# Gated cross-attention block with quantised convolutional feed-forward over eight batches

A Trainium2 kernel in raw Bass, and a series of changes to it. Each change is traced through the code, then its result is given.

The kernel runs two passes, `attention_pass` and `mlp_pass`, joined by `context_dram`; every engine has its own instruction stream, and semaphore counts order the streams. In the attention pass each of the 8 batches is cut into 32 units, two per head and four per pair of heads, and one unit's scores fill one half of the PSUM tensor `scores`. Per unit the tensor engine makes scores, transposes and projections, the vector engine makes row maxima, reciprocals and most low parts of split operands, the scalar engine makes exponentials and the high parts, and the GPSIMD engine normalises. `TASKS` places the 28 projection tasks of a batch in unit and part slots; each passes through `project`, `high_part` and `low_part`, counted by `task_done`, `task_high` and `task_low`. `Batch.upto` turns a position inside a batch into a running count, and the sync engine moves data by DMA, including the copies that fill the other 64 partitions of each head's `kHH`.

## The inputs

The reference program's inputs, by name, type and shape:

~~~text
x: float32 [8, 512, 512]
ctx_1024: float32 [8, 512, 512]
g_xattn: float32 [1]
g_ffn: float32 [1]
L0_xattn_Wq: float32 [1024, 512]
L0_xattn_bq: float32 [1024]
L0_xattn_Wk: float32 [1024, 512]
L0_xattn_bk: float32 [1024]
L0_xattn_Wv: float32 [1024, 512]
L0_xattn_bv: float32 [1024]
L0_xattn_Wo: float32 [512, 1024]
L0_ffn_w1: float32 [2048, 512]
L0_ffn_conv_w: float32 [2048, 1, 3]
L0_ffn_conv_b: float32 [2048]
L0_ffn_w2: float32 [512, 2048]
~~~

## The kernel

This version passes the check below. Parts that the changes do not touch are left out, as marked.

~~~python
from contextlib import ExitStack
import concourse.bass as bass
from concourse import mybir
P = 128
ALU = mybir.AluOpType
ACT = mybir.ActivationFunctionType
F32 = mybir.dt.float32
F32R = mybir.dt.float32r
BF16 = mybir.dt.bfloat16
AX_X = mybir.AxisListType.X
NB, S, D = 8, 512, 512
H, DK = 16, 64
HD = H * DK
F = 2048
DC = D // P
TC = S // P
NP = H // 2
FC = F // P
LN_EPS = 1e-5
QUANT_EPS = 1e-5
ROUND = 1.5 * 2.0**23
UNITS = 2 * H
TASKS = []
for _p in range(NP):
    TASKS.append((4 * _p, 1, "K", (_p + 1) % NP, (_p + 1) // NP))
    TASKS.append((4 * _p + 2, 1, "Q", (_p + 1) % NP, (_p + 1) // NP))
    TASKS.append((4 * _p + 3, 1, "V", (_p + 2) % NP, (_p + 2) // NP))
TASKS += [(27, 0, "X", 0, 1), (28, 0, "X", 1, 1), (29, 0, "X", 2, 1), (29, 1, "X", 3, 1)]
TASKS.sort(key=lambda t: t[:2])
FIRST_TASKS = [t for t in TASKS if t[4] == 1]
NFIRST, NTASKS = len(FIRST_TASKS), len(TASKS)
class Batch:
    def __init__(self, b, first=False, last=False):
        self.b, self.first, self.last = b, first, last
    def upto(self, per_batch, n):
        return self.b * per_batch + n
def wait(eng, sem, value):
    if isinstance(value, int) and value <= 0:
        return
    eng.wait_ge(sem, value)
def wait_apart(eng, sem, value):
    eng.wait_ge(sem, value)
    eng.nop(nofuse=True)
def over_batches(eng, body):
    body(Batch(0, first=True))
    with eng.Fori(1, NB - 1) as b:
        body(Batch(b))
    body(Batch(NB - 1, last=True))
def attention_pass(nc, x, ctx_t, wq_t, wk_t, wv_t, bq, bk, bv, ident_dram, context_dram):
    with ExitStack() as stack:
        def sb(name, shape, dt):
            return stack.enter_context(nc.sbuf_tensor(name, shape, dt))
        def sem(name):
            return stack.enter_context(nc.semaphore(name))
        scores = stack.enter_context(nc.psum_tensor("scores", [P, 2, 2, S], F32))
        turned = stack.enter_context(nc.psum_tensor("turned", [P, 2, TC, P], F32))
        proj = stack.enter_context(nc.psum_tensor("proj", [P, S], F32))
        out_acc = stack.enter_context(nc.psum_tensor("out_acc", [P, S], F32))
# ... lines 59 to 81 left out
        stage_in = [sem("stage_in0"), sem("stage_in1")]
        weight_high, weight_low = sem("weight_high"), sem("weight_low")
        x_in = sem("x_in")
        ct_in = [sem("ct_in0"), sem("ct_in1")]
        ct_high, ct_low = sem("ct_high"), sem("ct_low")
        stats_done, var_done, rstd_done, xn_done = sem("stats_done"), sem("var_done"), sem("rstd_done"), sem("xn_done")
        mean_done = sem("mean_done")
        task_done, task_high, task_low = sem("task_done"), sem("task_high"), sem("task_low")
        k_copied = [sem("k_copied0"), sem("k_copied1")]
        scores_done, max_done, exp_done = sem("scores_done"), sem("max_done"), sem("exp_done")
        inv_done, probs_done = sem("inv_done"), sem("probs_done")
        turned_done, pt_high, pt_low = sem("turned_done"), sem("pt_high"), sem("pt_low")
        pv_done, low_rows_done, context_done = sem("pv_done"), sem("low_rows_done"), sem("context_done")
        stored = [sem("stored0"), sem("stored1")]
        order = [(w, c) for w in ("v", "k", "q") for c in range(DC)]
        arrived = {"v": DC, "k": 2 * DC, "q": 3 * DC}
        w_dram = {"q": wq_t, "k": wk_t, "v": wv_t}
        w_scale = {"q": float(DK) ** -0.5, "k": 1.0, "v": 1.0}
        def scores_first(u):
            return u % 4 == 2
        def task_count(bt, n):
            return bt.upto(NTASKS, NFIRST + n + 1)
        def tasks_of(bt, u, part):
            return [(n, t[2], t[3], t[4]) for n, t in enumerate(TASKS)
                    if t[0] == u and t[1] == part and not (bt.last and t[4])]
        def done_tasks(bt, kind, which):
            for n, t in enumerate(TASKS):
                if t[2:4] == (kind, which):
                    if t[4] == 0:
                        return task_count(bt, n)
                    if bt.first:
                        return FIRST_TASKS.index(t) + 1
                    return bt.upto(NTASKS, NFIRST + n + 1 - NTASKS)
        def pt_half(pt, u):
            half = u % 2
            return pt[:, :, half * 2 * P:(half + 1) * 2 * P].rearrange("p c (q k) -> p c q k", q=2)
        def v_part(which, part):
            t = 2 * (which % 2)
            return vHL[:, which // 2 % 2, t:t + 2, :, part, :]
        def free_v(eng, bt, which, ahead):
            if bt is not None:
                wait(eng, pv_done, bt.upto(H, ahead * H + 4 * (which // 2) - 4))
        def free_pair(eng, bt, which, ahead):
            if bt is not None:
                wait(eng, scores_done, bt.upto(UNITS, ahead * UNITS + 4 * (which - 1)))
        block = stack.enter_context(nc.Block())
        @block.sync
        def _(sp):
# ... lines 130 to 133 left out
            sp.dma_start(bv_sb[:], bv).then_inc(consts_in, 16)
            for i, (w, c) in enumerate(order):
                wait(sp, weight_low, i - 1)
                stage = probs[:, i % 2].rearrange("p a s -> p (a s)")
# ... lines 138 to 140 left out
            for c in (2, 3):
                wait(sp, ct_low, c - 1)
                sp.dma_start(ct_raw[:, c % 2], ctx_t[0, c * P:(c + 1) * P, :]).then_inc(ct_in[c % 2], 16)
            def copy_k(bt, count, pair, ahead):
                sp.wait_ge(task_high, count)
                a = pair % 2
                sp.dma_start(kHH[64:128, a, 0].bitcast(F32), kHH[0:64, a, 0].bitcast(F32)).then_inc(k_copied[a], 16)
                sp.dma_start(kHH[0:64, a, 1].bitcast(F32), kHH[64:128, a, 1].bitcast(F32)).then_inc(k_copied[a], 16)
            copy_k(None, [t[2] for t in FIRST_TASKS].index("K") + 1, 0, 0)
            def body(bt):
                for u in range(UNITS):
                    if not bt.last:
                        if u == 2:
                            sp.wait_ge(task_done, done_tasks(bt, "X", TC - 1))
                            sp.dma_start(x_sb[:], x[bt.b + 1].rearrange("(t p) d -> p t d", p=P)).then_inc(x_in, 16)
                        if u in (4, 5):
                            sp.wait_ge(ct_low, bt.upto(DC, u - 1))
                            sp.dma_start(ct_raw[:, u % 2], ctx_t[bt.b + 1, (u - 4) * P:(u - 3) * P, :]).then_inc(ct_in[u % 2], 16)
                        if u == 25:
                            for c in (2, 3):
                                sp.wait_ge(ct_low, bt.upto(DC, DC + c - 1))
                                sp.dma_start(ct_raw[:, c % 2], ctx_t[bt.b + 1, c * P:(c + 1) * P, :]).then_inc(ct_in[c % 2], 16)
                    for n, kind, which, ahead in tasks_of(bt, u, 0) + tasks_of(bt, u, 1):
                        if kind == "K":
                            copy_k(bt, task_count(bt, n), which, ahead)
                    if u % 4 == 1 and not (bt.first and u == 1):
                        store(bt, u // 4 - 1)
                if bt.last:
                    store(bt, NP - 1)
            def store(bt, pair):
                sp.wait_ge(context_done, bt.upto(H, 2 * pair + 2))
                row = bt.b * NP + pair
                sp.dma_start(context_dram[row], context[:, pair % 2]).then_inc(stored[pair % 2], 16)
# ... lines 174 to 177 left out
        def _(pool):
            pool.memset(minus_half[:], -0.5).then_inc(half_set, 1)
            pool.wait_ge(half_set, 1)
            def inverse_deviation(n):
                pool.wait_ge(var_done, n + 1)
                pool.tensor_tensor(rstd[:], var_eps[:], minus_half[:], ALU.pow).then_inc(rstd_done, 1)
            def context_low(base, c):
                pool.wait_ge(ct_high, base + c + 1)
                pool.tensor_tensor(ctL[:, c], ct_raw[:, c % 2], ctH[:, c].bitcast(F32), ALU.subtract).then_inc(ct_low, 1)
            def normalise(bt, u):
                for q in range(2):
                    if q == 0:
                        wait_apart(pool, inv_done, bt.upto(UNITS, u + 1))
                    tile = probs[:, u % 2, q]
                    pool.tensor_scalar(tile, tile, inv_sum[:, u % 2, q:q + 1], 1.0, ALU.mult, ALU.mult).then_inc(probs_done, 1)
# ... lines 193 to 195 left out
            def body(bt):
                for u in range(UNITS):
                    normalise(bt, u)
                    if not bt.last:
                        if u == 14:
                            inverse_deviation(bt.b + 1)
                        if u in (24, 25):
                            for c in (2 * (u - 24), 2 * (u - 24) + 1):
                                context_low(bt.b * DC + DC, c)
            over_batches(pool, body)
        @block.scalar
        def _(act):
            def copy_scaled(out, in_, scale):
                return act.activation(out, in_, ACT.Copy, scale=scale)
            def context_high(base, c, count):
                act.wait_ge(ct_in[c % 2], base * 8 + 16 * (c // 2 + 1))
                if count is not None:
                    act.wait_ge(task_done, count)
                act.copy(ctH[:, c], ct_raw[:, c % 2]).then_inc(ct_high, 1)
            def high_part(bt, count, kind, which, ahead):
                act.wait_ge(task_done, count)
                if kind == "X":
                    dst = xnH[:, :, which * P:(which + 1) * P]
                    act.copy(dst, proj[:].rearrange("p (c q) -> p c q", c=DC)).then_inc(task_high, 1)
                elif kind == "V":
                    free_v(act, bt, which, ahead)
                    act.copy(v_part(which, 0), proj[:].rearrange("p (t h d) -> p t h d", t=2, h=4)).then_inc(task_high, 1)
                else:
                    free_pair(act, bt, which, ahead)
                    dst, bias = (qHL, bq8) if kind == "Q" else (kHH, bk_sb)
                    a = which % 2
                    act.activation(dst[0:64, a, 0], proj[0:64], ACT.Identity, bias=bias[0:64, which:which + 1])
                    act.activation(dst[64:128, a, 1], proj[64:128], ACT.Identity, bias=bias[64:128, which:which + 1]).then_inc(task_high, 1)
            act.wait_ge(consts_in, 64)
            act.mul(bq8[:], bq_sb[:], w_scale["q"]).then_inc(bias_scaled, 1)
            for c in (0, 1):
                context_high(0, c, None)
            for i, (w, c) in enumerate(order):
                act.wait_ge(stage_in[i % 2], 16 * (i // 2 + 1))
                copy_scaled(weights[w][0][:, c], probs[:, i % 2].rearrange("p a s -> p (a s)"), w_scale[w]).then_inc(weight_high, 1)
            for c in (2, 3):
                context_high(0, c, None)
            act.wait_ge(bias_scaled, 1)
            for n, t in enumerate(FIRST_TASKS):
                high_part(None, n + 1, t[2], t[3], 0)
            def exponentials(bt, u):
                act.wait_ge(max_done, bt.upto(UNITS, u + 1))
                wait(act, turned_done, bt.upto(UNITS, u - 1))
                wait(act, inv_done, bt.upto(UNITS, u - 1))
                for q in range(2):
                    act.activation(probs[:, u % 2, q], scores[:, u % 2, q], ACT.Exp, bias=neg_max[:, u % 2, q:q + 1],
                                   accum_out=row_sum[:, u % 2, q:q + 1]).then_inc(exp_done, 1)
            def turned_high(bt, u):
                act.wait_ge(turned_done, bt.upto(UNITS, u + 1))
                if u % 2 == 0:
                    wait(act, pv_done, bt.upto(H, u // 2))
                act.copy(pt_half(ptH, u), turned[:].rearrange("p q c k -> p c q k")).then_inc(pt_high, 1)
            def upper_rows(bt, h):
                act.wait_ge(pv_done, bt.upto(H, h + 1))
                wait(act, context_done, bt.upto(H, h))
                act.copy(low_rows[:], out_acc[64:128]).then_inc(low_rows_done, 1)
            exponentials(Batch(0), 0)
            def body(bt):
                for u in range(UNITS):
                    if u % 2 == 1 and not (bt.first and u == 1):
                        upper_rows(bt, u // 2 - 1)
                    if not (bt.first and u == 0):
                        turned_high(bt, u - 1)
                    for n, kind, which, ahead in tasks_of(bt, u, 0):
                        high_part(bt, task_count(bt, n), kind, which, ahead)
                    for n, kind, which, ahead in tasks_of(bt, u, 1):
                        high_part(bt, task_count(bt, n), kind, which, ahead)
                    if not (bt.last and u == UNITS - 1):
                        exponentials(bt, u + 1)
                    if u in (24, 25) and not bt.last:
                        last_reader = next(n for n, t in enumerate(TASKS) if t[2:] == ("K", NP - 1, 0))
                        for c in (2 * (u - 24), 2 * (u - 24) + 1):
                            context_high(bt.b * DC + DC, c, task_count(bt, last_reader))
                if bt.last:
                    turned_high(bt, UNITS - 1)
                    upper_rows(bt, H - 1)
            over_batches(act, body)
        @block.vector
        def _(dve):
            def layer_norm_stats(n):
                dve.wait_ge(x_in, n * 16 + 16)
                for t in range(TC):
                    ins = dve.bn_stats(stats[:, t], x_sb[:, t])
                ins.then_inc(stats_done, 1)
                wait_apart(dve, stats_done, n + 1)
                for t in range(TC):
                    ins = dve.bn_aggr(mean_var[:, t], stats[:, t])
                ins.then_inc(mean_done, 1)
                dve.wait_ge(mean_done, n + 1)
                dve.tensor_scalar(var_eps[:], mean_var[:, :, 1], LN_EPS, None, ALU.add).then_inc(var_done, 1)
            def layer_norm(n):
                dve.wait_ge(rstd_done, n + 1)
                for t in range(TC):
                    dve.tensor_scalar(x_sb[:, t], x_sb[:, t], mean_var[:, t, 0:1], rstd[:, t:t + 1],
                                      ALU.subtract, ALU.mult).then_inc(xn_done, 1)
            def low_part(bt, count, kind, which, ahead):
                dve.wait_ge(task_high, count)
                if kind == "X":
                    cols = slice(which * P, (which + 1) * P)
                    dve.tensor_tensor(xnL[:, :, cols], proj[:].rearrange("p (c q) -> p c q", c=DC), xnH[:, :, cols].bitcast(F32),
                                      ALU.subtract).then_inc(task_low, 1)
                elif kind == "V":
                    for t in range(2):
                        src = proj[:, t * 4 * DK:(t + 1) * 4 * DK].rearrange("p (h d) -> p h d", h=4)
                        ins = dve.tensor_tensor(v_part(which, 1)[:, t], src, v_part(which, 0)[:, t].bitcast(F32), ALU.subtract)
                    ins.then_inc(task_low, 1)
                else:
                    a, p = which % 2, slice(which, which + 1)
                    lo, hi = slice(0, 64), slice(64, 128)
                    src, bias = (qHL, bq8) if kind == "Q" else (kHH, bk_sb)
                    dst = (qHL[hi, a, 0], qHL[lo, a, 1]) if kind == "Q" else (kL[lo, a], kL[hi, a])
                    for head, rows in ((0, lo), (1, hi)):
                        ins = dve.scalar_tensor_tensor(dst[head], proj[rows], bias[rows, p], src[rows, a, head].bitcast(F32),
                                                       ALU.add, ALU.subtract)
                    ins.then_inc(task_low, 1)
            layer_norm_stats(0)
            for i, (w, c) in enumerate(order):
                dve.wait_ge(weight_high, i + 1)
                dve.scalar_tensor_tensor(weights[w][1][:, c], probs[:, i % 2].rearrange("p a s -> p (a s)"), w_scale[w],
                                         weights[w][0][:, c].bitcast(F32), ALU.mult, ALU.subtract).then_inc(weight_low, 1)
                if i == 0:
                    layer_norm(0)
            for n, t in enumerate(FIRST_TASKS):
                low_part(None, n + 1, t[2], t[3], 0)
            def row_max(bt, u):
                dve.wait_ge(scores_done, bt.upto(UNITS, u + 1))
                wait(dve, exp_done, bt.upto(2 * UNITS, 2 * u - 2))
                dve.tensor_reduce(neg_max[:, u % 2], scores[:, u % 2], AX_X, ALU.max, negate=True).then_inc(max_done, 1)
            def inverse_sum(bt, u):
                dve.wait_ge(exp_done, bt.upto(2 * UNITS, 2 * u + 2))
                wait(dve, probs_done, bt.upto(2 * UNITS, 2 * u - 2))
                dve.reciprocal(inv_sum[:, u % 2], row_sum[:, u % 2]).then_inc(inv_done, 1)
            def turned_low(bt, u):
                dve.wait_ge(pt_high, bt.upto(UNITS, u + 1))
                dve.tensor_tensor(pt_half(ptL, u), turned[:].rearrange("p q c k -> p c q k"), pt_half(ptH, u).bitcast(F32),
                                  ALU.subtract).then_inc(pt_low, 1)
            def add_context(bt, h):
                dve.wait_ge(low_rows_done, bt.upto(H, h + 1))
                if h % 2 == 0:
                    wait(dve, stored[h // 2 % 2], bt.upto(16 * NP // 2, 16 * (h // 4)))
                rows = slice(64 * (h % 2), 64 * (h % 2) + 64)
                dve.scalar_tensor_tensor(context[rows, h // 2 % 2], out_acc[0:64], bv_sb[:, h % H:h % H + 1], low_rows[:],
                                         ALU.add, ALU.add).then_inc(context_done, 1)
            row_max(Batch(0), 0)
            def body(bt):
                for u in range(UNITS):
                    inverse_sum(bt, u)
                    if scores_first(u):
                        row_max(bt, u + 1)
                    if not (bt.first and u == 0):
                        turned_low(bt, u - 1)
                    for n, kind, which, ahead in tasks_of(bt, u, 0):
                        low_part(bt, task_count(bt, n), kind, which, ahead)
                    if not scores_first(u) and not (bt.last and u == UNITS - 1):
                        row_max(bt, u + 1)
                    for n, kind, which, ahead in tasks_of(bt, u, 1):
                        low_part(bt, task_count(bt, n), kind, which, ahead)
                    if u % 2 == 1 and not (bt.first and u == 1):
                        add_context(bt, u // 2 - 1)
                    if not bt.last and u == 10:
                        layer_norm_stats(bt.b + 1)
                    if not bt.last and u == 16:
                        layer_norm(bt.b + 1)
                if bt.last:
                    turned_low(bt, UNITS - 1)
                    add_context(bt, H - 1)
            over_batches(dve, body)
        @block.tensor
        def _(pe):
            def terms(high_low_a, high_low_b):
                (aH, aL), (bH, bL) = high_low_a, high_low_b
                return (aH, bH), (aL, bH), (aH, bL)
            def project(bt, count, kind, which, ahead):
                wait(pe, task_high, count - 1)
                wait(pe, task_low, count - 1)
                if kind == "X":
                    pe.wait_ge(xn_done, which + 1 if bt is None else bt.upto(TC, TC + which + 1))
                    for c in range(DC):
                        mm = pe.transpose(proj[:, c * P:(c + 1) * P], x_sb[:, which, c * P:(c + 1) * P], ident[:])
                elif kind == "V":
                    if ahead or bt is None:
                        pe.wait_ge(ct_low, DC if bt is None else bt.upto(DC, 2 * DC))
                    v = which // 2
                    for i in range(2):
                        t = 2 * (which % 2) + i
                        out = proj[:, i * 4 * DK:(i + 1) * 4 * DK]
                        n = 0
                        for c in range(DC):
                            for a, b in terms((ctH, ctL), weights["v"]):
                                mm = pe.matmul(out, a[:, c, t * P:(t + 1) * P], b[:, c, v * 4 * DK:(v + 1) * 4 * DK],
                                               start=(n == 0), stop=(n == 3 * DC - 1))
                                n += 1
                else:
                    n = 0
                    for c in range(DC):
                        for a, b in terms(weights[kind.lower()], (xnH, xnL) if kind == "Q" else (ctH, ctL)):
                            mm = pe.matmul(proj[:], a[:, c, which * P:(which + 1) * P], b[:, c], start=(n == 0), stop=(n == 3 * DC - 1))
                            n += 1
                mm.then_inc(task_done, 1)
            pe.wait_ge(consts_in, 64)
            for n, t in enumerate(FIRST_TASKS):
                if t[2] in "VKQ":
                    pe.wait_ge(weight_low, arrived[t[2].lower()])
                project(None, n + 1, t[2], t[3], 0)
            def score(bt, u):
                h = u // 2
                head, a = h % 2, h // 2 % 2
                wait(pe, exp_done, bt.upto(2 * UNITS, 2 * u - 2))
                if u % 4 == 0:
                    pe.wait_ge(task_low, task_upto(bt, "Q", h // 2))
                    pe.wait_ge(k_copied[a], bt.upto(32 * NP // 2, 32 * (h // 4 + 1)))
                rows = slice(64 * head, 64 * head + 64)
                for q in range(2):
                    cols = slice((2 * (u % 2) + q) * P, (2 * (u % 2) + q + 1) * P)
                    out = scores[:, u % 2, q]
                    pe.matmul(out, qHL[:, a, head, cols], kHH[:, a, head], start=True, stop=False)
                    mm = pe.matmul(out, qHL[rows, a, head, cols], kL[rows, a], start=False, stop=True)
                mm.then_inc(scores_done, 1)
            def task_upto(bt, kind, which):
                n = next(n for n, t in enumerate(TASKS) if t[2:4] == (kind, which % NP))
                return task_count(bt, n) if which == NP else done_tasks(bt, kind, which)
            def turn(bt, u):
                pe.wait_ge(probs_done, bt.upto(2 * UNITS, 2 * u + 2))
                wait(pe, pt_high, bt.upto(UNITS, u))
                wait(pe, pt_low, bt.upto(UNITS, u))
                for q in range(2):
                    for c in range(TC):
                        mm = pe.transpose(turned[:, q, c], probs[:, u % 2, q, c * P:(c + 1) * P], ident[:])
                mm.then_inc(turned_done, 1)
            def weigh(bt, h):
                pe.wait_ge(pt_high, bt.upto(UNITS, 2 * h + 2))
                pe.wait_ge(pt_low, bt.upto(UNITS, 2 * h + 2))
                if h % 4 == 0:
                    pe.wait_ge(task_low, done_tasks(bt, "V", 2 * (h // 4) + 1))
                wait(pe, context_done, bt.upto(H, h))
                for c in range(TC):
                    v = vHL[:, h // 4 % 2, c, h % 4].rearrange("p a d -> p (a d)")
                    pe.matmul(out_acc[:], v, ptH[:, c], start=(c == 0), stop=False)
                    mm = pe.matmul(out_acc[:], v, ptL[:, c], start=False, stop=(c == TC - 1))
                mm.then_inc(pv_done, 1)
            score(Batch(0, first=True), 0)
            def body(bt):
                for u in range(UNITS):
                    if u % 2 == 1 and not (bt.first and u == 1):
                        weigh(bt, u // 2 - 1)
                    if scores_first(u):
                        score(bt, u + 1)
                    if not (bt.first and u == 0):
                        turn(bt, u - 1)
                    for n, kind, which, ahead in tasks_of(bt, u, 0):
                        project(bt, task_count(bt, n), kind, which, ahead)
                    if not scores_first(u) and not (bt.last and u == UNITS - 1):
                        score(bt, u + 1)
                    for n, kind, which, ahead in tasks_of(bt, u, 1):
                        project(bt, task_count(bt, n), kind, which, ahead)
                if bt.last:
                    turn(bt, UNITS - 1)
                    weigh(bt, H - 1)
            over_batches(pe, body)
def mlp_pass(nc, x, context_dram, wo_t, w1_t, w2_t, conv_w, conv_b, g_xattn, g_ffn, ident_dram, ident16_dram, out):
    with ExitStack() as stack:
        def sb(name, shape, dt):
            return stack.enter_context(nc.sbuf_tensor(name, shape, dt))
        def sem(name):
            return stack.enter_context(nc.semaphore(name))
        down_acc = stack.enter_context(nc.psum_tensor("down_acc", [P, TC, D], F32))
        wo_acc = stack.enter_context(nc.psum_tensor("wo_acc", [P, D], F32))
        up_acc = stack.enter_context(nc.psum_tensor("up_acc", [P, 2, S], F32))
        misc = stack.enter_context(nc.psum_tensor("misc", [P, S], F32))
        woH, woL = sb("woH", [P, NP, D], F32R), sb("woL", [P, NP, D], F32R)
        w1q, w2q = sb("w1q", [P, DC, F], BF16), sb("w2q", [P, FC, D], BF16)
# ... lines 472 to 510 left out
        WO_AFTER = {9: 0, 11: 1, 13: 2, 15: 3}
        block = stack.enter_context(nc.Block())
        def over_batches2(eng, body):
            body(Batch(0, first=True), 0)
            with eng.Fori(0, (NB - 2) // 2) as two:
                body(Batch(two * 2 + 1), 1)
                body(Batch(two * 2 + 2), 0)
            body(Batch(NB - 1, last=True), 1)
        @block.sync
        def _(sp):
            def load_context(n, c):
                wait(sp, c_low, n * NP + c - 1)
                sp.dma_start(c_raw[:, c % 2], context_dram[n * NP + c]).then_inc(c_in[c % 2], 16)
# ... lines 524 to 540 left out
            def body(bt, par):
                if not bt.last:
                    for c in range(2):
                        load_context(bt.b + 1, c)
                    wait(sp, stored[1 - par], store_count(bt, par, 1 - par))
                    sp.dma_start(x1[:, 1 - par], x[bt.b + 1].rearrange("(t p) d -> p t d", p=P)).then_inc(x_in[1 - par], 16)
                    for c in range(2, NP):
                        load_context(bt.b + 1, c)
                for t in range(TC):
                    sp.wait_ge(out_done, bt.upto(TC, t + 1))
                    rows = out[bt.b].rearrange("(t p) d -> t p d", p=P)
                    sp.dma_start(rows[t], x1[:, par, t]).then_inc(stored[par], 16)
            def store_count(bt, par, of):
                return bt.upto(8 * TC, 8 * TC if par == 1 else 0)
            over_batches2(sp, body)
            for a in range(2):
                sp.wait_ge(stored[a], 16 * TC * NB // 2)
        @block.gpsimd
        def _(pool):
# ... lines 560 to 563 left out
            def context_low(n, c):
                pool.wait_ge(c_high, n * NP + c + 1)
                pool.tensor_tensor(cL[:, c], c_raw[:, c % 2], cH[:, c].bitcast(F32), ALU.subtract).then_inc(c_low, 1)
            def inverse_deviation(n):
                pool.wait_ge(var_done, n + 1)
                pool.tensor_tensor(rstd[:], var_eps[:], minus_half[:], ALU.pow).then_inc(rstd_done, 1)
# ... lines 570 to 572 left out
            def add_left_tap(bt, f):
                pool.wait_ge(products_done, bt.upto(FC, f + 1))
                pool.tensor_tensor(conv[:, f % 2], conv[:, f % 2], left_tap[:, f % 2], ALU.add).then_inc(left_added, 1)
            def body(bt, par):
                for f in range(FC):
                    add_left_tap(bt, f)
                    if f < NP and not bt.last:
                        context_low(bt.b + 1, f)
                if not bt.last:
                    inverse_deviation(bt.b + 1)
                pool.wait_ge(down_quant_done, bt.upto(1, 1))
                for f in range(1, FC, 2):
                    pool.tensor_tensor(act_out[:, f], act_out[:, f], down_quant[:], ALU.mult).then_inc(scaled_odd, 1)
            over_batches2(pool, body)
        @block.scalar
        def _(act):
# ... lines 589 to 593 left out
            def context_high(n, c, count):
                act.wait_ge(c_in[c % 2], 64 * n + 16 * (c // 2 + 1))
                wait(act, wo_done, count)
                act.copy(cH[:, c], c_raw[:, c % 2]).then_inc(c_high, 1)
            def copy_xqT(n, par, t):
                act.wait_ge(xqT_turned, n * TC + t + 1)
                cols = misc[:].bitcast(BF16)[:, 0:D].rearrange("p (c q) -> p c q", c=DC)
                act.copy(xqT[:, par, :, t * P:(t + 1) * P], cols).then_inc(xqT_done, 1)
            def copy_up_scale(n):
                act.wait_ge(up_spread, n + 1)
                wait(act, hidden_done, n * FC)
                act.copy(up_scale[:], misc[:]).then_inc(up_scale_done, 1)
# ... lines 606 to 616 left out
            def silu(bt, f):
                act.wait_ge(conv_done, bt.upto(FC, f + 1))
                if f == 0 and bt.first:
                    act.wait_ge(w_free, 2)
                if f == 0:
                    wait(act, act_q_done, bt.upto(FC, 0))
                act.activation(act_out[:, f], conv[:, f % 2], ACT.Silu).then_inc(act_done, 1)
            def body(bt, par):
                for f in range(FC):
                    if f >= 2:
                        silu(bt, f - 2)
                    tap_products(bt, f)
                    if f < NP and not bt.last:
                        context_high(bt.b + 1, f, bt.upto(TC, TC))
                silu(bt, FC - 2)
                silu(bt, FC - 1)
                act.wait_ge(down_spread, bt.upto(1, 1))
                wait(act, scaled_even, bt.upto(FC // 2, 0))
                wait(act, scaled_odd, bt.upto(FC // 2, 0))
                act.copy(down_quant[:], misc[:]).then_inc(down_quant_done, 1)
                if not bt.last:
                    for t in range(TC):
                        copy_xqT(bt.b + 1, 1 - par, t)
                    copy_up_scale(bt.b + 1)
            over_batches2(act, body)
        @block.vector
        def _(dve):
            class Chain:
                def __init__(self, before):
                    self.before, self.n = before, 0
                def then(self, ins, apart=False):
                    self.n += 1
                    ins.then_inc(dve_step, 1)
                    (wait_apart if apart else wait)(dve, dve_step, self.before + self.n)
            stage = act_out[:].rearrange("p c s -> p (c s)")
            def add_attention(n, par, t):
# ... lines 653 to 656 left out
                dve.wait_ge(x1_done, n * TC + t + 1)
                return dve.bn_stats(stats[:, t], x1[:, par, t])
            def variances(chain, n, last_stats):
                chain.then(last_stats, apart=True)
                for t in range(TC):
                    ins = dve.bn_aggr(mean_var[:, t], stats[:, t])
                chain.then(ins)
                dve.tensor_scalar(var_eps[:], mean_var[:, :, 1], LN_EPS, None, ALU.add).then_inc(var_done, 1)
            def quantise_tile(chain, n, par, t):
# ... lines 666 to 668 left out
                chain.then(dve.tensor_scalar(tile, x1[:, par, t], mean_var[:, t, 0:1], rstd[:, col], ALU.subtract, ALU.mult))
                chain.then(dve.tensor_reduce(up_max[:, col], tile, AX_X, ALU.max, apply_absolute_value=True))
                chain.then(dve.tensor_scalar(up_step[:, col], up_max[:, col], QUANT_EPS, 1 / 127, ALU.max, ALU.mult))
                chain.then(dve.reciprocal(up_inv[:, col], up_step[:, col]))
# ... lines 673 to 685 left out
            def quantise_weight(i, wq):
                dve.wait_ge(w_in, 32 + 16 * i)
                head.then(dve.tensor_reduce(part_sum[:, i], stage.rearrange("p (a b) -> p a b", a=32), AX_X, ALU.add, apply_absolute_value=True))
                dve.tensor_reduce(abs_sum[:, i:i + 1], part_sum[:, i], AX_X, ALU.add).then_inc(w_summed, 1)
                dve.wait_ge(w_total, i + 1)
# ... lines 691 to 703 left out
            HEAD = head.n
            OWN, AHEAD = 4, 2 + TC * 5
# ... lines 706 to 711 left out
            def add_right_tap(bt, f):
                dve.wait_ge(left_added, bt.upto(FC, f + 1))
                dve.scalar_tensor_tensor(conv[:, f % 2], hidden[:, f % 2, 2:S + 2], taps[:, f, 2:3], conv[:, f % 2],
                                         ALU.mult, ALU.add).then_inc(conv_done, 1)
            def body(bt, par):
                chain = Chain(bt.upto(OWN + AHEAD, HEAD))
                for f in range(FC):
                    if f >= 2:
                        add_right_tap(bt, f - 2)
                    scale_hidden(bt, f)
                    if f in WO_AFTER and not bt.last:
                        last_stats = add_attention(bt.b + 1, 1 - par, WO_AFTER[f])
                    if f == 12:
                        dve.wait_ge(act_done, bt.upto(FC, FC // 2))
                        dve.tensor_reduce(act_max[:, 0], act_out[:, 0:FC // 2].rearrange("p f s -> p s f"), AX_X, ALU.max,
                                          apply_absolute_value=True)
                add_right_tap(bt, FC - 2)
                add_right_tap(bt, FC - 1)
                if not bt.last:
                    variances(chain, bt.b + 1, last_stats)
                dve.wait_ge(act_done, bt.upto(FC, FC))
                chain.then(dve.tensor_reduce(act_max[:, 1], act_out[:, FC // 2:].rearrange("p f s -> p s f"), AX_X, ALU.max,
                                             apply_absolute_value=True))
                dve.tensor_tensor(act_max[:, 0], act_max[:, 0], act_max[:, 1], ALU.max).then_inc(act_max_done, 1)
                dve.wait_ge(max_turned, bt.upto(1, 1))
                ins = dve.tensor_reduce(down_max[:], misc[:].rearrange("p (t k) -> p t k", t=TC), AX_X, ALU.max)
                chain.then(ins)
                chain.then(dve.tensor_scalar(down_step[:], down_max[:], QUANT_EPS, 1 / 127, ALU.max, ALU.mult))
                chain.then(dve.reciprocal(down_inv[:], down_step[:]))
                dve.tensor_scalar(out_gain[:], down_step[:], down_gain[:], None, ALU.mult)
                for t in range(TC):
                    ins = dve.tensor_scalar(diag[:, t], ident[:], down_inv[:, t:t + 1], None, ALU.mult)
                ins.then_inc(down_diag, 1)
                dve.wait_ge(down_quant_done, bt.upto(1, 1))
                for f in range(FC):
                    if f % 2 == 0:
                        dve.tensor_tensor(act_out[:, f], act_out[:, f], down_quant[:], ALU.mult).then_inc(scaled_even, 1)
                        wait_apart(dve, scaled_even, bt.upto(FC // 2, f // 2 + 1))
                    else:
                        wait_apart(dve, scaled_odd, bt.upto(FC // 2, f // 2 + 1))
                    dve.tensor_scalar(act_q[:, f], act_out[:, f], ROUND, ROUND, ALU.add, ALU.subtract).then_inc(act_q_done, 1)
                    if f % 4 == 3 and not bt.last:
                        quantise_tile(chain, bt.b + 1, 1 - par, f // 4)
                if not bt.last:
                    assert chain.n == OWN + AHEAD
                for t in range(TC):
                    if t == 0:
                        dve.wait_ge(down_done, bt.upto(1, 1))
                    dve.scalar_tensor_tensor(x1[:, par, t], down_acc[:, t], out_gain[:, t:t + 1], x1[:, par, t], ALU.mult, ALU.add).then_inc(out_done, 1)
            over_batches2(dve, body)
        @block.tensor
        def _(pe):
# ... lines 764 to 783 left out
            def spread_up_scale(n):
                pe.wait_ge(up_diag, n + 1)
                pe.wait_ge(xqT_done, n * TC + TC)
                pe.matmul(misc[:], ones[:], diag[:].rearrange("p t k -> p (t k)"), start=True, stop=True).then_inc(up_spread, 1)
            pe.wait_ge(ones_set, 1)
            pe.wait_ge(consts_in, 96)
            pe.wait_ge(w_summed, 1)
            pe.matmul(misc[:, 0:1], ones[:], abs_sum[:, 0:1], start=True, stop=True).then_inc(w_total, 1)
            pe.wait_ge(wo_low, 1)
            for t in range(TC):
# ... lines 794 to 798 left out
            pe.wait_ge(up_scale_done, 1)
            pe.matmul(misc[:, 0:1], ones[:], abs_sum[:, 1:2], start=True, stop=True).then_inc(w_total, 1)
            def up(bt, par, f):
                wait(pe, hidden_done, bt.upto(FC, f - 1))
                for c in range(DC):
                    mm = pe.matmul(up_acc[:, f % 2], w1q[:, c, f * P:(f + 1) * P], xqT[:, par, c], start=(c == 0), stop=(c == DC - 1))
                mm.then_inc(up_done, 1)
# ... lines 806 to 813 left out
            def body(bt, par):
                for f in range(FC):
                    up(bt, par, f)
                    if f in WO_AFTER and not bt.last:
                        wo_tile(bt.b + 1, WO_AFTER[f])
                pe.wait_ge(act_max_done, bt.upto(1, 1))
                for t in range(TC):
                    mm = pe.transpose(misc[:, t * P:(t + 1) * P], act_max[:, 0, t * P:(t + 1) * P], ident[:])
                mm.then_inc(max_turned, 1)
                pe.wait_ge(down_diag, bt.upto(1, 1))
                pe.matmul(misc[:], ones[:], diag[:].rearrange("p t k -> p (t k)"), start=True, stop=True).then_inc(down_spread, 1)
                for f in range(FC):
                    down(bt, f)
                    if f % 4 == 3 and not bt.last:
                        turn_xq(bt.b + 1, f // 4, bt.upto(1, 1))
                if not bt.last:
                    spread_up_scale(bt.b + 1)
            over_batches2(pe, body)
def gated_cross_attention_block(nc, x, ctx_t, wq_t, wk_t, wv_t, bq, bk, bv, wo_t, w1_t, w2_t, conv_w, conv_b,
                                g_xattn, g_ffn, ident, ident16, out):
    context_dram = nc.dram_tensor("context_dram", [NB * NP, P, S], F32).ap()
    attention_pass(nc, x, ctx_t, wq_t, wk_t, wv_t, bq, bk, bv, ident, context_dram)
    mlp_pass(nc, x, context_dram, wo_t, w1_t, w2_t, conv_w, conv_b, g_xattn, g_ffn, ident, ident16, out)
def kernel(x, ctx_1024, g_xattn, g_ffn, L0_xattn_Wq, L0_xattn_bq, L0_xattn_Wk, L0_xattn_bk, L0_xattn_Wv, L0_xattn_bv,
# ... lines 838 to 842 left out
    def turned(a, *axes):
        return np.ascontiguousarray(np.transpose(np.asarray(a), axes or None))
# ... lines 845 to 859 left out
    args = {name: nc.dram_tensor(f"in_{name}", a.shape, mybir.dt.from_np(a.dtype), kind="ExternalInput").ap()
            for name, a in arrays.items()}
    out = nc.dram_tensor("out_x", (NB, S, D), F32, kind="ExternalOutput").ap()
# ... lines 863 to 866 left out
~~~

## The check

Each version is built for the chip and then run in the instruction-level simulator with its race detector on. The run must end, and the outputs must be finite and agree with the reference within bounds. A version can fail by a data race (a PSUM bank conflict among them), a semaphore race, a deadlock, NaN or inf, wrong values, a read of memory that it has not written, or a refusal by the build. The simulator fills memory that was never written with NaN and refuses most reads of bytes that still belong to an earlier tile.

## Change 1, to the kernel above

~~~diff
--- before.py
+++ after.py
@@ -23,9 +23,9 @@
 TASKS = []
 for _p in range(NP):
     TASKS.append((4 * _p, 1, "K", (_p + 1) % NP, (_p + 1) // NP))
-    TASKS.append((4 * _p + 2, 1, "Q", (_p + 1) % NP, (_p + 1) // NP))
+    TASKS.append((4 * _p + 1, 1, "Q", (_p + 1) % NP, (_p + 1) // NP))
     TASKS.append((4 * _p + 3, 1, "V", (_p + 2) % NP, (_p + 2) // NP))
-TASKS += [(27, 0, "X", 0, 1), (28, 0, "X", 1, 1), (29, 0, "X", 2, 1), (29, 1, "X", 3, 1)]
+TASKS += [(26, 0, "X", 0, 1), (26, 1, "X", 1, 1), (27, 0, "X", 2, 1), (28, 0, "X", 3, 1)]
 TASKS.sort(key=lambda t: t[:2])
 FIRST_TASKS = [t for t in TASKS if t[4] == 1]
 NFIRST, NTASKS = len(FIRST_TASKS), len(TASKS)
~~~

The change issues each Q task one unit earlier, at `4 * _p + 1`, and moves the four X tasks from units 27 to 29 to units 26 to 28. Two things are to be checked: whether the Q projection of the last pair has read `xnH` and `xnL` before the X tasks overwrite them, and whether the earlier Q task finds its half of `qHL` free under `free_pair`.

The last Q task of the current batch has `_p = 6`: unit 25, part 1, index 19 in the sorted `TASKS`, so it raises `task_done` to 28b + 28. X0 stands at (26, 0) with index 20 and count 28b + 29. `high_part` begins with `act.wait_ge(task_done, count)`, so `xnH` is written after that Q projection has finished reading, and `low_part` writes `xnL` only after the matching `task_high`. The next batch's Q at (29, 1) follows X3 at (28, 0), and `project` waits for `count - 1` on `task_high` and `task_low`.

A Q task in unit 4p + 1 fills half (p + 1) % 2 of `qHL`, last read by pair p - 1 in units 4p - 4 to 4p - 1. `free_pair` waits for `scores_done` at 32b + 4p, the count after unit 4p - 1; for the next batch's pair 0 it is 32b + 32 - 4 = 32b + 28. The tensor engine issues that `score` in unit 4p - 2, ahead of the Q task. The new content is read by `score` of unit 4p + 4, which waits on `task_low` through this Q. Both buffers are free when written.

Verdict: it passes the check.

Result: the version passed the check.

## Change 2, to the kernel above

~~~diff
--- before.py
+++ after.py
@@ -341,22 +341,18 @@
                 rows = slice(64 * (h % 2), 64 * (h % 2) + 64)
                 dve.scalar_tensor_tensor(context[rows, h // 2 % 2], out_acc[0:64], bv_sb[:, h % H:h % H + 1], low_rows[:],
                                          ALU.add, ALU.add).then_inc(context_done, 1)
-            row_max(Batch(0), 0)
             def body(bt):
                 for u in range(UNITS):
+                    row_max(bt, u)
+                    if u % 2 == 1 and not (bt.first and u == 1):
+                        add_context(bt, u // 2 - 1)
                     inverse_sum(bt, u)
-                    if scores_first(u):
-                        row_max(bt, u + 1)
+                    for n, kind, which, ahead in tasks_of(bt, u, 0):
+                        low_part(bt, task_count(bt, n), kind, which, ahead)
                     if not (bt.first and u == 0):
                         turned_low(bt, u - 1)
-                    for n, kind, which, ahead in tasks_of(bt, u, 0):
-                        low_part(bt, task_count(bt, n), kind, which, ahead)
-                    if not scores_first(u) and not (bt.last and u == UNITS - 1):
-                        row_max(bt, u + 1)
                     for n, kind, which, ahead in tasks_of(bt, u, 1):
                         low_part(bt, task_count(bt, n), kind, which, ahead)
-                    if u % 2 == 1 and not (bt.first and u == 1):
-                        add_context(bt, u // 2 - 1)
                     if not bt.last and u == 10:
                         layer_norm_stats(bt.b + 1)
                     if not bt.last and u == 16:
~~~

The change reorders the vector engine's unit so that `row_max(bt, u)` opens it, `add_context` precedes `inverse_sum`, and part-0 `low_part` calls precede `turned_low`. Two things are to be checked: whether `exponentials(bt, u + 1)` can get its `max_done` count without a cycle of waits, and whether `add_context`'s wait on `low_rows_done` depends only on work the vector engine has already issued.

`exponentials(bt, u + 1)` waits for `max_done` at 32b + u + 2, raised by `row_max(bt, u + 1)`, first in vector unit u + 1. To reach it the vector engine finishes unit u. There `inverse_sum` needs `exponentials(bt, u)` from scalar unit u - 1, while `turned_low(bt, u - 1)` and the `low_part` calls need `turned_high` and `high_part`, which the scalar engine issues in unit u before `exponentials(bt, u + 1)`. On the tensor engine `turn(bt, u - 1)` asks `pt_low` only through unit u - 2, and `score(bt, u + 1)` asks `exp_done` only through unit u - 1. No wait returns to `row_max(bt, u + 1)`, and 32 calls per batch keep the count.

For odd u, `add_context(bt, h)` with h = u // 2 - 1 waits for `upper_rows`, which opens scalar unit u. The scalar engine arrives there after `exponentials(bt, u)`, released by the `row_max(bt, u)` just in front. `upper_rows` needs `weigh(bt, h)`, whose `pt_low` of 2h + 2 = u - 1 came from vector unit u - 1, and `context_done` from vector unit u - 2. All of it is already issued.

Verdict: it passes the check.

Result: the version passed the check.

## Change 3, on top of change 2

~~~diff
--- before.py
+++ after.py
@@ -23,9 +23,9 @@
 TASKS = []
 for _p in range(NP):
     TASKS.append((4 * _p, 1, "K", (_p + 1) % NP, (_p + 1) // NP))
-    TASKS.append((4 * _p + 2, 1, "Q", (_p + 1) % NP, (_p + 1) // NP))
+    TASKS.append((4 * _p + 1, 1, "Q", (_p + 1) % NP, (_p + 1) // NP))
     TASKS.append((4 * _p + 3, 1, "V", (_p + 2) % NP, (_p + 2) // NP))
-TASKS += [(27, 0, "X", 0, 1), (28, 0, "X", 1, 1), (29, 0, "X", 2, 1), (29, 1, "X", 3, 1)]
+TASKS += [(26, 0, "X", 0, 1), (26, 1, "X", 1, 1), (27, 0, "X", 2, 1), (28, 0, "X", 3, 1)]
 TASKS.sort(key=lambda t: t[:2])
 FIRST_TASKS = [t for t in TASKS if t[4] == 1]
 NFIRST, NTASKS = len(FIRST_TASKS), len(TASKS)
@@ -97,8 +97,6 @@
         arrived = {"v": DC, "k": 2 * DC, "q": 3 * DC}
         w_dram = {"q": wq_t, "k": wk_t, "v": wv_t}
         w_scale = {"q": float(DK) ** -0.5, "k": 1.0, "v": 1.0}
-        def scores_first(u):
-            return u % 4 == 2
         def task_count(bt, n):
             return bt.upto(NTASKS, NFIRST + n + 1)
         def tasks_of(bt, u, part):
@@ -254,19 +252,17 @@
                 act.wait_ge(pv_done, bt.upto(H, h + 1))
                 wait(act, context_done, bt.upto(H, h))
                 act.copy(low_rows[:], out_acc[64:128]).then_inc(low_rows_done, 1)
-            exponentials(Batch(0), 0)
             def body(bt):
                 for u in range(UNITS):
                     if u % 2 == 1 and not (bt.first and u == 1):
                         upper_rows(bt, u // 2 - 1)
+                    exponentials(bt, u)
+                    for n, kind, which, ahead in tasks_of(bt, u, 0):
+                        high_part(bt, task_count(bt, n), kind, which, ahead)
                     if not (bt.first and u == 0):
                         turned_high(bt, u - 1)
-                    for n, kind, which, ahead in tasks_of(bt, u, 0):
-                        high_part(bt, task_count(bt, n), kind, which, ahead)
                     for n, kind, which, ahead in tasks_of(bt, u, 1):
                         high_part(bt, task_count(bt, n), kind, which, ahead)
-                    if not (bt.last and u == UNITS - 1):
-                        exponentials(bt, u + 1)
                     if u in (24, 25) and not bt.last:
                         last_reader = next(n for n, t in enumerate(TASKS) if t[2:] == ("K", NP - 1, 0))
                         for c in (2 * (u - 24), 2 * (u - 24) + 1):
@@ -403,8 +399,9 @@
                 head, a = h % 2, h // 2 % 2
                 wait(pe, exp_done, bt.upto(2 * UNITS, 2 * u - 2))
                 if u % 4 == 0:
-                    pe.wait_ge(task_low, task_upto(bt, "Q", h // 2))
-                    pe.wait_ge(k_copied[a], bt.upto(32 * NP // 2, 32 * (h // 4 + 1)))
+                    pe.wait_ge(task_low, max_count(bt, ("K", h // 2), ("Q", h // 2)))
+                    n_before = h // 4 + 1
+                    pe.wait_ge(k_copied[a], bt.upto(32 * NP // 2, 32 * n_before))
                 rows = slice(64 * head, 64 * head + 64)
                 for q in range(2):
                     cols = slice((2 * (u % 2) + q) * P, (2 * (u % 2) + q + 1) * P)
@@ -412,9 +409,8 @@
                     pe.matmul(out, qHL[:, a, head, cols], kHH[:, a, head], start=True, stop=False)
                     mm = pe.matmul(out, qHL[rows, a, head, cols], kL[rows, a], start=False, stop=True)
                 mm.then_inc(scores_done, 1)
-            def task_upto(bt, kind, which):
-                n = next(n for n, t in enumerate(TASKS) if t[2:4] == (kind, which % NP))
-                return task_count(bt, n) if which == NP else done_tasks(bt, kind, which)
+            def max_count(bt, *which):
+                return done_tasks(bt, *which[-1])
             def turn(bt, u):
                 pe.wait_ge(probs_done, bt.upto(2 * UNITS, 2 * u + 2))
                 wait(pe, pt_high, bt.upto(UNITS, u))
@@ -434,19 +430,15 @@
                     pe.matmul(out_acc[:], v, ptH[:, c], start=(c == 0), stop=False)
                     mm = pe.matmul(out_acc[:], v, ptL[:, c], start=False, stop=(c == TC - 1))
                 mm.then_inc(pv_done, 1)
-            score(Batch(0, first=True), 0)
             def body(bt):
                 for u in range(UNITS):
                     if u % 2 == 1 and not (bt.first and u == 1):
                         weigh(bt, u // 2 - 1)
-                    if scores_first(u):
-                        score(bt, u + 1)
+                    score(bt, u)
+                    for n, kind, which, ahead in tasks_of(bt, u, 0):
+                        project(bt, task_count(bt, n), kind, which, ahead)
                     if not (bt.first and u == 0):
                         turn(bt, u - 1)
-                    for n, kind, which, ahead in tasks_of(bt, u, 0):
-                        project(bt, task_count(bt, n), kind, which, ahead)
-                    if not scores_first(u) and not (bt.last and u == UNITS - 1):
-                        score(bt, u + 1)
                     for n, kind, which, ahead in tasks_of(bt, u, 1):
                         project(bt, task_count(bt, n), kind, which, ahead)
                 if bt.last:
~~~

The change makes the tensor and scalar engines handle unit `u`'s scores and exponentials inside unit `u`, issues Q and X tasks earlier, and replaces `task_upto` with `max_count`. Two things are to be checked: whether the count from `max_count` covers both K and Q of the pair that `score` reads, and whether the three engines' new orders leave no cycle of waits.

`max_count` returns `done_tasks(bt, *which[-1])`, the Q count. For pair p + 1, K stands at (4p, 1) and Q at (4p + 1, 1), indices 3p and 3p + 1; for the next batch's pair 0 they are 25 and 26, and in `FIRST_TASKS` the counts are 6 and 7. `task_low` rises once per task in this order, so the Q count includes K. The copied rows keep their own wait, 128b + 32 * `n_before` on `k_copied[a]`. `score` now runs only for u from 0 to 31, so `h // 2` stays below `NP`.

One order serves all three engines in unit u: `weigh`, `upper_rows`, `score(bt, u)`, `row_max`, `add_context`, `exponentials(bt, u)`, `inverse_sum`, part 0, `turn(bt, u - 1)`, `turned_high`, `turned_low`, part 1. Each engine's stream is a subsequence of it. Every wait points left in this list or to an earlier unit: `score` and `exponentials` ask for unit u - 2 of `exp_done`, `turned_done` and `inv_done`, `weigh` for the `pt_low` count u - 1, raised in vector unit u - 1, and `turn` for `inverse_sum(bt, u - 1)` through `normalise`. Q arrives three units before its `score`. No cycle can form.

Verdict: it passes the check.

Result: the version passed the check.

## Change 4, on top of change 3

~~~diff
--- before.py
+++ after.py
@@ -430,6 +430,7 @@
                     pe.matmul(out_acc[:], v, ptH[:, c], start=(c == 0), stop=False)
                     mm = pe.matmul(out_acc[:], v, ptL[:, c], start=False, stop=(c == TC - 1))
                 mm.then_inc(pv_done, 1)
+            score(Batch(0, first=True), 0)
             def body(bt):
                 for u in range(UNITS):
                     if u % 2 == 1 and not (bt.first and u == 1):
~~~

The change adds a call `score(Batch(0, first=True), 0)` before the tensor engine's `body`, whose loop calls `score(bt, u)` for each unit. Two things are to be checked: whether each count of `scores_done` that `row_max` awaits stands for the unit it reads, and whether no matmul writes `scores[:, 0]` while `row_max` or `exponentials` still reads it.

In the version it starts from, `score(bt, u)` runs once per unit, so count 32b + u + 1 of `scores_done` stands for unit u. The added call scores unit 0 of the first batch once before `body`, giving count 1, and `body` scores it again, giving count 2. `row_max(bt, 0)` waits for 1, which matches its unit. `row_max(bt, 1)` waits for 2, which the second `score` of unit 0 supplies, so from unit 1 on each count comes one unit too early.

Both calls have u = 0 and write `scores[:, 0, q]`, 512 fp32 or 2048 bytes each, over 128 partitions. In the second call the `exp_done` value is 2 * 0 - 2 = -2, and `wait` returns at once; `task_low` and `k_copied[0]` were satisfied for the first call. Its `start=True` matmul therefore goes out while count 1 lets `row_max(bt, 0)` read `scores[:, 0]`, and nothing orders the two. The Trainium skill's page "PSUM — Partial Sum Buffer" states that hardware does not arbitrate such an access to one bank and quadrant. This collision falls in unit 0, ahead of the shifted count in unit 1.

Verdict: it fails with a data race.

Result: the version failed with a data race.

~~~text
PsumBankConflict: PSUM bank conflict (core 0): DVE READ(scores) and the earlier PE WRITE(scores) both use PSUM bank 0, partitions 0-31, and nothing orders them: the earlier instruction is PE instruction #93 and engine DVE is only synchronized with PE instructions through #92. Two engines may not access one 2048-byte PSUM bank within the same 32-partition quadrant at the same time, reads included and whether or not their bytes overlap (here partitions 0-127 on PE and 0-127 on DVE): the bank is one single-ported RAM per partition and the hardware does not arbitrate. On trn2 the NEFF runs to completion and NRT reports TRAINIUM_NC_ERROR_TYPE_PSUM_COLLISION (NRT_EXEC_COMPLETED_WITH_ERR, code 1004), a colliding read can return corrupted data and a colliding Activation or DVE write is mostly dropped; measured for every pairing of a PE write, an Activation read or write and a DVE read or write in one block, clean across quadrants and across banks. Order the two with a semaphore wait, or put them on different banks. (neuron-cc's scheduler fences such pairs, in a pass concourse does not run; Tile serializes the accesses to each PSUM bank.)
[cut]
~~~
